# A change to a kernel

A Trainium2 kernel in Tile for eight cores. Each change is traced through the code before it is run; then its result is given, and at the end why.

## The inputs

From the reference program:

~~~python
kernel_name = 'mk_recurrent_d1_jaxref_r4_e8a0e9'
~~~

The reference program's inputs, by name, type and shape, before any split over the cores:

~~~text
L0_attn_x: bfloat16 [16, 512, 256]
L0_attn_w_in: bfloat16 [768, 256]
L0_attn_b_in: bfloat16 [768]
L0_attn_w_out: bfloat16 [256, 256]
L0_attn_b_out: bfloat16 [256]
L0_ffn_gate_w: bfloat16 [8, 256]
L0_ffn_w_gate: bfloat16 [8, 128, 256]
L0_ffn_w_up: bfloat16 [8, 128, 256]
L0_ffn_w_down: bfloat16 [8, 256, 128]
~~~

## The kernel

This version passes the check below.

~~~python
from concourse import mybir, masks, bass
from concourse.libnrt import get_dma_mask_from_physical, logical_to_physical_core_id, PhysicalAddress
CORE = ("core_a", "core_b", "hbm")
BF = mybir.dt.bfloat16
F32 = mybir.dt.float32
ALU = mybir.AluOpType
ACT = mybir.ActivationFunctionType
AX = mybir.AxisListType
SYNC = mybir.DependencyInfo(mybir.DependencyClass.Sync, mybir.DependencyReason.DATA)
FULL = 128 * 128
NT = 15
def input_shard_spec():
    return {"L0_attn_x": (CORE, None, None), "L0_ffn_w_gate": (CORE, None, None),
            "L0_ffn_w_up": (CORE, None, None), "L0_ffn_w_down": (CORE, None, None)}
def kernel(tc, ins, outs):
    nc = tc.nc
    x, out = ins["L0_attn_x"], outs[0]
    xv = x.rearrange("b (t p) d -> p (b t) d", p=128)
    ov = out.rearrange("(r b) (t p) d -> p r (b t) d", p=128, b=2)
    from contextlib import ExitStack
    with ExitStack() as es:
        const = es.enter_context(tc.sbuf_pool(name="const", bufs=1))
        work = es.enter_context(tc.sbuf_pool(name="work", bufs=2))
        ppool = es.enter_context(tc.sbuf_pool(name="pp", bufs=4))
        psA = es.enter_context(tc.psum_pool(name="psA", bufs=2))
        psB = es.enter_context(tc.psum_pool(name="psB", bufs=2))
        psM = es.enter_context(tc.psum_pool(name="psM", bufs=2))
        xs = const.tile([128, 8, 256], BF, name="xs")
        win_n = const.tile([128, 6, 256], BF, name="win_n")
        wiv = ins["L0_attn_w_in"].rearrange("(e p) d -> p e d", p=128)
        gw_n = const.tile([8, 256], BF, name="gw_n")
        we_n = const.tile([128, 6, 128], BF, name="we_n")
        wout_n = const.tile([128, 2, 256], BF, name="wout_n")
        bq_n = const.tile([128, 2], BF, name="bq_n")
        bv_n = const.tile([128, 2], BF, name="bv_n")
        bo_n = const.tile([1, 256], BF, name="bo_n")
        nc.sync.dma_start(out=xs[:, 0:2, :], in_=xv[:, 0:2, :])
        nc.scalar.dma_start(out=win_n[:, 0:4, :], in_=wiv[:, 0:4, :])
        nc.sync.dma_start(out=xs[:, 2:4, :], in_=xv[:, 2:4, :])
        nc.scalar.dma_start(out=bq_n[:], in_=ins["L0_attn_b_in"][0:256].rearrange("(e p) -> p e", p=128))
        nc.sync.dma_start(out=xs[:, 4:8, :], in_=xv[:, 4:8, :])
        nc.scalar.dma_start(out=gw_n[:], in_=ins["L0_ffn_gate_w"][:, :])
        nc.sync.dma_start(out=we_n[:, 0:2, :], in_=ins["L0_ffn_w_gate"].rearrange("o i (k d) -> i (o k) d", k=2))
        nc.scalar.dma_start(out=we_n[:, 2:4, :], in_=ins["L0_ffn_w_up"].rearrange("o i (k d) -> i (o k) d", k=2))
        nc.sync.dma_start(out=we_n[:, 4:6, :], in_=ins["L0_ffn_w_down"].rearrange("o (k p) i -> p (o k) i", p=128))
        nc.sync.dma_start(out=win_n[:, 4:6, :], in_=wiv[:, 4:6, :])
        nc.sync.dma_start(out=wout_n[:], in_=ins["L0_attn_w_out"].rearrange("(e p) d -> p e d", p=128))
        nc.sync.dma_start(out=bv_n[:], in_=ins["L0_attn_b_in"][512:768].rearrange("(e p) -> p e", p=128))
        nc.sync.dma_start(out=bo_n[:], in_=ins["L0_attn_b_out"].rearrange("(o d) -> o d", o=1))
        E = mybir.EngineType
        ms = es.enter_context(ExitStack())
        acts = ExitStack()
        acts.enter_context(tc.manual_schedule(engines={E.Activation}))
        hs = ExitStack()
        hs.enter_context(tc.manual_schedule(engines={E.DVE, E.Pool}))
        ident = const.tile([128, 128], BF, name="ident")
        masks.make_identity(nc, ident[:])
        shift = const.tile([128, 1], F32, name="shift")
        nc.vector.memset(shift[:], -64.0)
        mh = const.tile([128, 8], F32, name="mh")
        nc.vector.memset(mh[:], -0.5)
        ones = const.tile([128, 128], BF, name="ones")
        nc.vector.memset(ones[:], 1.0)
        mV = const.tile([128, 4], F32, name="mV")
        it = const.tile([128, 8], F32, name="it")
        nc.gpsimd.iota(it[:], [[1, 8]], base=-8, channel_multiplier=0, allow_small_or_imprecise_dtypes=True)
        pidx = const.tile([128, 1], mybir.dt.int32, name="pidx")
        nc.gpsimd.iota(pidx[:], [[0, 1]], base=0, channel_multiplier=1)
        hidx = const.tile([128, 1], mybir.dt.int32, name="hidx")
        nc.vector.tensor_scalar(hidx[:], pidx[:], 4, 3, ALU.logical_shift_right, ALU.bitwise_and)
        hf = const.tile([128, 1], F32, name="hf")
        nc.vector.tensor_copy(hf[:], hidx[:])
        for v in range(4):
            nc.vector.tensor_scalar(mV[:, v:v + 1], hf[:], float(v), None, ALU.is_equal)
        keep = const.tile([128, 2, 128], BF, name="keep")
        nc.gpsimd.affine_select(keep[:, 0, :], ones[:], pattern=[[1, 128]], compare_op=ALU.is_ge, fill=0.0, base=0, channel_multiplier=-1)
        nc.gpsimd.affine_select(keep[:, 1, :], ones[:], pattern=[[-1, 128]], compare_op=ALU.is_ge, fill=0.0, base=0, channel_multiplier=1)
        utri = const.tile([128, 128], BF, name="utri")
        nc.gpsimd.affine_select(utri[:], ones[:], pattern=[[1, 128]], compare_op=ALU.is_gt, fill=0.0, base=0, channel_multiplier=-1)
        k128 = const.tile([128, 8], F32, name="k128")
        nc.gpsimd.iota(k128[:], [[128, 8]], base=0, channel_multiplier=0, allow_small_or_imprecise_dtypes=True)
        jidx = const.tile([128, NT], F32, name="jidx")
        nc.gpsimd.iota(jidx[:], [[1, NT]], base=0, channel_multiplier=0, allow_small_or_imprecise_dtypes=True)
        ltri = const.tile([128, 8, 8], F32, name="ltri")
        nc.gpsimd.memset(ltri[:], 1.0)
        nc.gpsimd.affine_select(ltri[:], ltri[:], pattern=[[1, 8], [-1, 8]], compare_op=ALU.is_gt, fill=0.0, base=0, channel_multiplier=0)
        xd = nc.dram_tensor("xd", [NT * 128, 256], BF)
        yd = nc.dram_tensor("yd", [NT * 128, 256], BF)
        zt = const.tile([128, 256], BF, name="zt")
        nc.gpsimd.memset(zt[:], 0.0)
        def zero_xd():
            nc.gpsimd.dma_start(out=xd.rearrange("(j p) d -> p j d", p=128), in_=zt[:].unsqueeze(1).to_broadcast([128, NT, 256]))
        front = [0]
        def wtile(shape, dt):
            front[0] += 1
            if front[0] % 2 and ("moe" not in stored or "moe_done" in stored):
                return psM.tile(shape, dt, tag="w", name="wm")
            return psB.tile(shape, dt, tag="w", name="wb")
        stored = {}
        deferred = []
        def defer(f):
            if slots[0]:
                deferred.append(f)
            else:
                f()
        slots = [False]
        def evac(dst, src):
            nc.vector.tensor_copy(dst, src)
        stats = const.tile([128, 8, 6], F32, name="stats")
        mv = const.tile([128, 8, 2], F32, name="mv")
        rstd = const.tile([128, 8], F32, name="rstd")
        ve = const.tile([128, 8], F32, name="ve")
        xn = const.tile([128, 8, 256], BF, name="xn")
        xT = const.tile([128, 2, 8, 128], BF, name="xT")
        xnT = const.tile([128, 2, 8, 128], BF, name="xnT")
        def tposes(dst, src, p, copy):
            ps = wtile([128, 2, 2, 128], BF)
            for j in range(2):
                for dk in range(2):
                    nc.tensor.transpose(ps[:, dk, j, :], src[:, 2 * p + j, dk * 128:(dk + 1) * 128], ident[:])
            if copy is evac:
                evac(dst[:, :, 2 * p:2 * p + 2, :], ps[:])
            else:
                defer(lambda: copy(dst[:, :, 2 * p:2 * p + 2, :], ps[:]))
        def bn(p):
            for t in range(2 * p, 2 * p + 2):
                nc.vector.bn_stats(stats[:, t, :], xs[:, t, :])
        def agg(p):
            ts = slice(2 * p, 2 * p + 2)
            for t in range(2 * p, 2 * p + 2):
                nc.vector.bn_aggr(mv[:, t, :], stats[:, t, :])
            nc.vector.tensor_scalar(ve[:, ts], mv[:, ts, 1], 1e-5, None, ALU.add)
            nc.gpsimd.tensor_tensor(rstd[:, ts], ve[:, ts], mh[:, ts], ALU.pow)
        normed = set()
        def normalise(p):
            if p in normed:
                return
            normed.add(p)
            for t in range(2 * p, 2 * p + 2):
                nc.vector.tensor_scalar(xn[:, t, :], xs[:, t, :], mv[:, t, 0:1], rstd[:, t:t + 1], ALU.subtract, ALU.mult)
        def norm(p):
            normalise(p)
            tposes(xnT, xn, p, nc.scalar.copy if p < 2 else evac)
        def norm_w(t):
            if t in (4, 6):
                normalise(t // 2)
            xweight(t)
        winT = const.tile([128, 2, 6, 128], BF, name="winT")
        woT = const.tile([128, 2, 2, 128], BF, name="woT")
        bq = const.tile([128, 2], F32, name="bq")
        qT = const.tile([128, 2, 1024], BF, name="qT")
        kX = const.tile([128, 4, 2, 1024], BF, name="kX")
        v1 = const.tile([128, 8, 16, 17], BF, name="v1")
        co = const.tile([128, 256], BF, name="co")
        def win_qk():
            ps = wtile([128, 2, 4, 128], BF)
            for e in (0, 2, 1, 3):
                for dk in range(2):
                    nc.tensor.transpose(ps[:, dk, e, :], win_n[:, e, dk * 128:(dk + 1) * 128], ident[:])
            nc.scalar.copy(winT[:, :, 0:4, :], ps[:])
        def win_vo():
            ps = wtile([128, 2, 4, 128], BF)
            for e in range(2):
                for dk in range(2):
                    nc.tensor.transpose(ps[:, dk, e, :], win_n[:, 4 + e, dk * 128:(dk + 1) * 128], ident[:])
                    nc.tensor.transpose(ps[:, dk, 2 + e, :], wout_n[:, e, dk * 128:(dk + 1) * 128], ident[:])
            evac(winT[:, :, 4:6, :], ps[:, :, 0:2, :])
            evac(woT[:], ps[:, :, 2:4, :])
        kfull = const.tile([128, 2, 1024], BF, name="kfull")
        def kproj(p, et):
            sl = slice(256 * p, 256 * p + 256)
            ps = wtile([128, 256], F32)
            for dk in range(2):
                nc.tensor.matmul(ps[:], winT[:, dk, 2 + et, :], xnT[:, dk, 2 * p:2 * p + 2, :], start=dk == 0, stop=dk == 1)
            def out(copy):
                copy(kfull[:, et, sl], ps[:])
                for v in range(4):
                    nc.vector.tensor_scalar(kX[:, v, et, sl], kfull[:, et, sl], mV[:, v:v + 1], None, ALU.mult)
            if p < 2:
                defer(lambda: out(nc.scalar.copy))
            else:
                out(nc.vector.tensor_copy)
        def qproj(p, et):
            sl = slice(256 * p, 256 * p + 256)
            pq = wtile([128, 256], F32)
            for dk in range(2):
                nc.tensor.matmul(pq[:], winT[:, dk, et, :], xnT[:, dk, 2 * p:2 * p + 2, :], start=dk == 0, stop=dk == 1)
            if p < 2:
                defer(lambda: nc.scalar.activation(qT[:, et, sl], pq[:], ACT.Identity, bias=bq[:, et:et + 1]))
            else:
                nc.vector.tensor_scalar(qT[:, et, sl], pq[:], bq[:, et:et + 1], None, ALU.add)
        def qk(p, et):
            kproj(p, et)
            qproj(p, et)
        def vproj(p):
            t = 2 * p
            ps = wtile([128, 2, 256], F32)
            for j in range(2):
                for dk in range(2):
                    nc.tensor.matmul(ps[:, j, :], xnT[:, dk, t + j, :], winT[:, dk, 4:6, :], start=dk == 0, stop=dk == 1)
            src = ps[:].rearrange("p j (h c) -> p j h c", c=16)
            evac(v1[:, t:t + 2, :, 0:16], src)
        def co_row():
            ps = wtile([1, 256], F32)
            for dk in range(2):
                nc.tensor.matmul(ps[:], bv_n[:, dk:dk + 1], woT[:, dk, :, :], start=dk == 0, stop=False)
            nc.tensor.matmul(ps[:], ones[0:1, 0:1], bo_n[:], start=False, stop=True)
            nc.vector.tensor_copy(co[0:1, :], ps[:])
        cob = const.tile([128, 256], F32, name="cob")
        xnc = const.tile([128, 8, 256], BF, name="xnc")
        def co_all():
            ps = wtile([128, 256], F32)
            nc.tensor.matmul(ps[:], ones[:], co[:], start=True, stop=True)
            nc.vector.tensor_copy(cob[:], ps[:])
        def add_co(t):
            nc.gpsimd.tensor_tensor(xnc[:, t, :], xn[:, t, :], cob[:], ALU.add)
            with_co.add(t)
        with_co = set()
        xw = const.tile([128, 8, 256], BF, name="xw")
        rw = const.tile([128, 8], F32, name="rw")
        slot = const.tile([128, 8], mybir.dt.uint32, name="slot")
        eid = const.tile([128, NT], mybir.dt.int32, name="eid")
        R8 = [128, 8, 8]
        gwT = const.tile([128, 2, 8], BF, name="gwT")
        def gw_t():
            psg = wtile([128, 2, 8], BF)
            for dk in range(2):
                nc.tensor.transpose(psg[:, dk, :], gw_n[:, dk * 128:(dk + 1) * 128], ident[0:8, 0:8])
            evac(gwT[:], psg[:])
        def routing():
            lg = wtile([128, 9, 8], F32)
            for t in range(8):
                for dk in range(2):
                    nc.tensor.matmul(lg[:, t, :], xT[:, dk, t, :], gwT[:, dk, :], start=dk == 0, stop=dk == 1)
            for dk in range(2):
                nc.tensor.matmul(lg[:, 8, :], ones[:], gwT[:, dk, :], start=dk == 0, stop=dk == 1)
            G = const.tile([128, 8], F32, name="G")
            nc.vector.tensor_copy(G[:], lg[:, 8, :])
            yield 0
            with tc.high_priority():
                L = const.tile(R8, F32, name="L")
                nc.vector.tensor_tensor(L[:], G[:].unsqueeze(1).to_broadcast(R8), mv[:, :, 0:1].to_broadcast(R8), ALU.mult)
                nc.vector.tensor_tensor(L[:], lg[:, 0:8, :], L[:], ALU.subtract)
                top = const.tile([128, 8], F32, name="top")
                nc.vector.tensor_reduce(top[:], L[:], AX.X, ALU.max)
                eq = const.tile(R8, F32, name="eq")
                nc.vector.tensor_tensor(eq[:], L[:], top[:].unsqueeze(2).to_broadcast(R8), ALU.is_equal)
                nc.vector.tensor_tensor(eq[:], eq[:], it[:].unsqueeze(1).to_broadcast(R8), ALU.mult)
                first = const.tile([128, 8], F32, name="first")
                nc.vector.tensor_reduce(first[:], eq[:], AX.X, ALU.min)
                oh = const.tile(R8, BF, name="oh")
                nc.vector.tensor_tensor(oh[:], it[:].unsqueeze(1).to_broadcast(R8), first[:].unsqueeze(2).to_broadcast(R8), ALU.is_equal)
                rk = wtile([128, 9, 8], F32)
                nc.tensor.matmul(rk[:, 0:8, :], utri[:], oh[:], start=True, stop=False, skip_group_check=True)
                for t in range(8):
                    if t == 0:
                        nc.tensor.matmul(rk[:, 8, :], ones[:], oh[:, 0, :], start=False, stop=False, skip_group_check=True)
                        nc.tensor.matmul(rk[:, 1:8, :], ones[:], oh[:, 0:1, :].to_broadcast([128, 7, 8]), start=False, stop=False, skip_group_check=True)
                    else:
                        nc.tensor.matmul(rk[:, t + 1:9, :], ones[:], oh[:, t:t + 1, :].to_broadcast([128, 8 - t, 8]), start=False, stop=t == 7, skip_group_check=True)
                z = const.tile([128, 8], F32, name="z")
                nc.vector.tensor_tensor(z[:], top[:], rstd[:], ALU.mult)
                tot = const.tile([128, 8], F32, name="tot")
                nc.vector.tensor_copy(tot[:], rk[:, 8, :])
                tmp = const.tile(R8, F32, name="tmp")
                nc.vector.tensor_tensor(tmp[:], tot[:].unsqueeze(2).to_broadcast(R8), k128[:].unsqueeze(1).to_broadcast(R8), ALU.is_gt)
                ce = const.tile([128, 8], F32, name="ce")
                nc.vector.tensor_reduce(ce[:], tmp[:], AX.X, ALU.add)
                nc.vector.tensor_tensor(tmp[:], ltri[:], ce[:].unsqueeze(1).to_broadcast(R8), ALU.mult)
                be = const.tile([128, 8], F32, name="be")
                nc.vector.tensor_reduce(be[:], tmp[:], AX.X, ALU.add)
                b128 = const.tile([128, 8], F32, name="b128")
                nc.vector.tensor_scalar(b128[:], be[:], 128.0, None, ALU.mult)
                tmp2 = const.tile(R8, F32, name="tmp2")
                nc.vector.tensor_tensor(tmp2[:], rk[:, 0:8, :], b128[:].unsqueeze(1).to_broadcast(R8), ALU.add)
                nc.vector.tensor_tensor(tmp2[:], tmp2[:], oh[:], ALU.mult)
                sf = const.tile([128, 8], F32, name="sf")
                nc.vector.tensor_reduce(sf[:], tmp2[:], AX.X, ALU.add)
                nc.vector.tensor_copy(slot[:], sf[:])
                nc.vector.tensor_tensor(be[:], be[:], ce[:], ALU.add)
                R15 = [128, NT, 8]
                tmp3 = const.tile(R15, F32, name="tmp3")
                nc.vector.tensor_tensor(tmp3[:], jidx[:].unsqueeze(2).to_broadcast(R15), be[:].unsqueeze(1).to_broadcast(R15), ALU.is_ge)
                ef = const.tile([128, NT], F32, name="ef")
                nc.vector.tensor_reduce(ef[:], tmp3[:], AX.X, ALU.add)
                nc.vector.tensor_scalar(eid[:], ef[:], 7.0, None, ALU.min)
            yield 3
            nc.scalar.activation(rw[:], z[:], ACT.Tanh, scale=0.5)
            nc.vector.tensor_scalar(rw[:], rw[:], 0.5, 0.5, ALU.mult, ALU.add)
        scat = []
        def xweight(t):
            nc.vector.tensor_scalar(xw[:, t, :], xn[:, t, :], rw[:, t:t + 1], None, ALU.mult)
        def scatter(t):
            i = nc.gpsimd.indirect_dma_start(out=xd[:, :], out_offset=bass.IndirectOffsetOnAxis(ap=slot[:, t:t + 1], axis=0), in_=xw[:, t, :], in_offset=None)
            for p in scat:
                tc.declare_no_dep(i.ins, p.ins.name, reason="slots are unique")
            scat.append(i)
        wmine = const.tile([128, 768], BF, name="wmine")
        wall = const.tile([128, 8, 768], BF, name="wall")
        def wexp():
            ps = wtile([128, 6, 128], BF)
            for i in range(6):
                nc.tensor.transpose(ps[:, i, :], we_n[:, i, :], ident[:])
            def share():
                evac(wmine[:].rearrange("p (i c) -> p i c", c=128), ps[:])
                with tc.collective(replica_groups=[list(range(8))], shared_outs=[wall[:]], sems=1) as cc:
                    cc.remote_dma_broadcast_einops(wall[:], wmine[:], remote_sem=cc.sems[0], repeat="R p f -> S p R f")
                    cc.wait_inc(cc.sems[0], 16, acquire=[wall[:]])
            share()
        xsrt = const.tile([128, NT, 256], BF, name="xsrt")
        ysil = const.tile([128, NT, 256], BF, name="ysil")
        gt = const.tile([128, 8, 256], BF, name="gt")
        groups = [(0, 4), (4, 8), (8, 12), (12, 15)]
        regs = {}
        def moe_load():
            for g0, g1 in groups:
                ld = nc.sync.dma_start(out=xsrt[:, g0:g1, :], in_=xd[g0 * 128:g1 * 128, :].rearrange("(j p) d -> p j d", p=128))
                for p in scat:
                    tc.add_manual_dep(ld.ins, p.ins.name, SYNC, reason="sorted rows")
            _, vals = nc.values_load_multi_w_load_instructions(eid[0:1, 0:NT], engines=[mybir.EngineType.PE], min_val=0, max_val=7,
                                                               skip_runtime_bounds_check_because="clamped to 0..7 above")
            for j in range(NT):
                regs[j] = vals[j]
        pairs = [(j, min(j + 2, NT)) for j in range(0, NT, 2)]
        live = {}
        def moe_t(p):
            g0, g1 = pairs[p]
            n = g1 - g0
            ps = psB.tile([128, 2, 2, 128], BF, tag="w", name="wt")
            for j in range(n):
                for dk in range(2):
                    nc.tensor.transpose(ps[:, dk, j, :], xsrt[:, g0 + j, dk * 128:(dk + 1) * 128], ident[:])
            xsT = live[p, "x"] = work.tile([128, 2, 2, 128], BF, tag="xsT", name="xsT")
            evac(xsT[:, :, 0:n, :], ps[:, :, 0:n, :])
        def moe_gu(p):
            g0, g1 = pairs[p]
            gu = live[p, "gu"] = psM.tile([128, 2, 2, 128], F32, tag="w", name="gu")
            xsT = live.pop((p, "x"))
            for j in range(g1 - g0):
                for i in range(2):
                    for dk in range(2):
                        o = 256 * i + 128 * dk
                        nc.tensor.matmul(gu[:, i, j, :], wall[:, bass.ds(regs[g0 + j], 1), o:o + 128], xsT[:, dk, j, :], start=dk == 0, stop=dk == 1)
        def moe_h(p):
            g0, g1 = pairs[p]
            n = g1 - g0
            gu = live.pop((p, "gu"))
            th = work.tile([128, 2, 128], F32, tag="th")
            nc.scalar.activation(th[:, 0:n, :], gu[:, 0, 0:n, :], ACT.Tanh, scale=0.5)
            hh = live[p, "h"] = work.tile([128, 2, 128], BF, tag="hh", bufs=3, name="hh")
            nc.vector.scalar_tensor_tensor(th[:, 0:n, :], th[:, 0:n, :], 1.0, gu[:, 0, 0:n, :], ALU.add, ALU.mult)
            nc.vector.tensor_tensor(hh[:, 0:n, :], th[:, 0:n, :], gu[:, 1, 0:n, :], ALU.mult)
        def moe_y(p):
            g0, g1 = pairs[p]
            hh = live.pop((p, "h"))
            yp = live[p, "y"] = psM.tile([128, 2, 256], F32, tag="w", name="yp")
            for j in range(g1 - g0):
                nc.tensor.matmul(yp[:, j, :], hh[:, j, :], wall[:, bass.ds(regs[g0 + j], 1), 512:768], start=True, stop=True)
        def moe_s(p):
            g0, g1 = pairs[p]
            n = g1 - g0
            yp = live.pop((p, "y"))
            ty = work.tile([128, 2, 256], F32, tag="ty")
            nc.scalar.activation(ty[:, 0:n, :], yp[:, 0:n, :], ACT.Tanh, scale=0.25)
            nc.vector.scalar_tensor_tensor(ysil[:, g0:g1, :], ty[:, 0:n, :], 1.0, yp[:, 0:n, :], ALU.add, ALU.mult)
            if p % 2:
                g0 -= 2
                nc.sync.dma_start(out=yd[g0 * 128:g1 * 128, :].rearrange("(j p) d -> p j d", p=128), in_=ysil[:, g0:g1, :])
        def moe_pipe():
            n = len(pairs)
            for k in range(2 * n + 5):
                for f, at in ((moe_s, 6), (moe_h, 3), (moe_y, 5), (moe_gu, 2), (moe_t, 0)):
                    if k >= at and (k - at) % 2 == 0 and (k - at) // 2 < n:
                        f((k - at) // 2)
                yield
        def gather(t):
            nc.gpsimd.indirect_dma_start(out=gt[:, t, :], out_offset=None, in_=yd[:, :], in_offset=bass.IndirectOffsetOnAxis(ap=slot[:, t:t + 1], axis=0))
        NCH = 8
        mine = const.tile([128, NCH, 256], BF, name="mine")
        recv = [const.tile([128, 8, 1, 256], BF, name=f"recv{i}") for i in range(NCH)]
        P = {}
        ops = [(b, kt, et, v) for b in range(2) for kt in range(4) for et in range(2) for v in range(4)]
        PS = {}
        def span(kt):
            return max(kt - 1, 0), min(kt + 2, 4)
        def score(i):
            b, kt, et, v = ops[i]
            g0, g1 = span(kt)
            n = (g1 - g0) * 128
            ps = PS[i] = psA.tile([128, 2, 512], F32, tag="s", name="s")
            for j in range(2):
                r = 64 * j
                nc.tensor.matmul(ps[:, j, 0:n], kX[r:r + 64, v, et, b * 512 + kt * 128:b * 512 + kt * 128 + 128],
                                 qT[r:r + 64, et, b * 512 + g0 * 128:b * 512 + g1 * 128], start=True, stop=True)
        def expo(i, on_dve):
            b, kt, et, v = ops[i]
            g0, g1 = span(kt)
            n = (g1 - g0) * 128
            if (b, kt) not in P:
                P[(b, kt)] = ppool.tile([128, 16, 384], BF, tag="P", name="P")
            Pt = P[(b, kt)]
            h0 = et * 8 + v
            off = (g0 - (kt - 1)) * 128
            nc.scalar.activation(Pt[:, h0:h0 + 5:4, off:off + n], PS.pop(i)[:, :, 0:n], ACT.Exp, bias=shift[:, 0:1], scale=0.25)
            each = (b, kt, et) in ((1, 2, 1), (1, 3, 1))
            if each:
                blk = Pt[:, h0:h0 + 5:4, 0:128]
                with tc.high_priority():
                    nc.vector.tensor_tensor(blk, blk, keep[:, 0:1, :].to_broadcast([128, 2, 128]), ALU.mult)
            if v == 3:
                hs = slice(et * 8, et * 8 + 8)
                for side in range(2):
                    if kt == 3 * side or (each and side == 0):
                        continue
                    blk = Pt[:, hs, 256 * side:256 * side + 128]
                    if on_dve:
                        with tc.high_priority() if i >= 47 and not each else ExitStack():
                            nc.vector.tensor_tensor(blk, blk, keep[:, side:side + 1, :].to_broadcast([128, 8, 128]), ALU.mult)
                    else:
                        sg = 2 * side - 1
                        nc.gpsimd.affine_select(blk, blk, pattern=[[0, 8], [-sg, 128]], compare_op=ALU.is_ge, fill=0.0, base=0, channel_multiplier=sg)
        sbuf_s = const.tile([128, 8, 256], BF, name="sbuf_s")
        ctxs = {}
        rds = const.tile([128, 8, 16], F32, name="rds")
        flags = const.tile([128, 8], F32, name="flags")
        def check_rows(cc):
            cl = work.tile([128, 8, 16], F32, tag="sg", name="cl")
            nc.vector.tensor_scalar(cl[:], rds[:], 1e-33, 1e31, ALU.max, ALU.min)
            nc.vector.tensor_tensor(cl[:], cl[:], rds[:], ALU.is_equal)
            cb = const.tile([128, 1], BF, name="cb")
            with nc.allow_low_precision(reason="counts up to 128"):
                nc.vector.tensor_reduce(cb[:], cl[:], AX.XY, ALU.add)
            yield
            pf = psB.tile([128, 1], F32, tag="w", name="pf")
            nc.tensor.matmul(pf[:], ones[:], cb[:], start=True, stop=True)
            fm = const.tile([128, 1], F32, name="fm")
            nc.scalar.copy(fm[:], pf[:])
            cc.remote_dma_broadcast_einops(flags[:], fm[:], remote_sem=cc.sems[NCH], repeat="R p f -> S p (R f)")
            cc.wait_inc(cc.sems[NCH], 16, acquire=[flags[:]])
        def fallback():
            st = ppool.tile([128, 16, 384], BF, tag="P", name="st")
            kf, qf, vf, mf, xf = st[:, 0:8, :], st[:, 8, 0:256], st[:, 9:12, 0:272], st[:, 12, :], st[:, 13, 0:256]
            fb = ppool.tile([128, 16, 384], BF, tag="P", name="fb")
            mk = fb[:, 14:16, :].rearrange("p a b -> p (a b)")
            nc.vector.memset(mk[:, 128:512], 0.0)
            nc.vector.memset(mk[:, 0:128], -1e30)
            nc.vector.memset(mk[:, 512:640], -1e30)
            for d in (1, 3):
                sg = 2 - d
                nc.gpsimd.affine_select(mk[:, 128 * d:128 * d + 128], mk[:, 128 * d:128 * d + 128], pattern=[[sg, 128]],
                                        compare_op=ALU.is_ge, fill=-1e30, base=0, channel_multiplier=-sg)
            with tc.For_i(0, 2) as b, tc.For_i(0, 2) as half:
                for j2 in range(2):
                    tq = b * 4 + half * 2 + j2
                    k0 = b * 512 + half * 128
                    nc.vector.tensor_copy(qf.rearrange("p (e q) -> p e q", e=2), qT[:, :, bass.ds(b * 512 + half * 256 + j2 * 128, 128)])
                    nc.vector.tensor_copy(kf.rearrange("p (v e) k -> p v e k", e=2), kX[:, :, :, bass.ds(k0, 384)])
                    nc.vector.tensor_copy(vf, v1[:, bass.ds(b * 4 + half, 3), :, :].rearrange("p t h c -> p t (h c)"))
                    nc.vector.tensor_copy(mf, mk[:, bass.ds((2 - j2) * 128 - half * 128, 384)])
                    nc.vector.tensor_copy(xf.unsqueeze(1), xn[:, bass.ds(tq, 1), :])
                    cp = psM.tile([128, 16, 17], F32, tag="w", name="fcp")
                    for g in range(8):
                        et, v = g // 4, g % 4
                        ps = psA.tile([128, 2, 512], F32, tag="s", name="fs")
                        for j in range(2):
                            r = 64 * j
                            nc.tensor.matmul(ps[:, j, 0:384], qf[r:r + 64, et * 128:et * 128 + 128], kf[r:r + 64, 2 * v + et, :], start=True, stop=False)
                        for j in range(2):
                            nc.tensor.matmul(ps[:, j, 0:384], ident[:], mf, start=False, stop=True)
                        mx = work.tile([128, 2], F32, tag="rd", name="mx")
                        nc.vector.tensor_reduce(mx[:], ps[:, :, 0:384], AX.X, ALU.max)
                        nc.vector.tensor_scalar(mx[:], mx[:], -0.25, None, ALU.mult)
                        pq = fb[:, 4 * (g % 2):4 * (g % 2) + 2, :]
                        for j in range(2):
                            nc.scalar.activation(pq[:, j, :], ps[:, j, 0:384], ACT.Exp, bias=mx[:, j:j + 1], scale=0.25)
                        pt = psB.tile([128, 2, 3, 128], BF, tag="w", name="fpt")
                        pk = fb[:, 4 * (g % 2) + 2:4 * (g % 2) + 4, :]
                        for j in range(2):
                            for k in range(3):
                                nc.tensor.transpose(pt[:, j, k, :], pq[:, j, k * 128:(k + 1) * 128], ident[:])
                        nc.vector.tensor_copy(pk, pt[:].rearrange("p j k c -> p j (k c)"))
                        for j in range(2):
                            h = et * 8 + v + 4 * j
                            for k in range(3):
                                nc.tensor.matmul(cp[:, h, :], pk[:, j, k * 128:(k + 1) * 128], vf[:, k, 17 * h:17 * h + 17], start=k == 0, stop=k == 2)
                    rd = work.tile([128, 16], F32, tag="fr", name="fr")
                    nc.vector.reciprocal(rd[:], cp[:, :, 16])
                    ctx = work.tile([128, 16, 16], BF, tag="ctx", name="ctx")
                    nc.vector.tensor_tensor(ctx[:], cp[:, :, 0:16], rd[:].unsqueeze(2).to_broadcast([128, 16, 16]), ALU.mult)
                    cf = ctx[:].rearrange("p a b -> p (a b)")
                    pc = psB.tile([128, 2, 128], BF, tag="w", name="fpc")
                    for dk in range(2):
                        nc.tensor.transpose(pc[:, dk, :], cf[:, dk * 128:(dk + 1) * 128], ident[:])
                    cT = work.tile([128, 2, 128], BF, tag="cT")
                    nc.vector.tensor_copy(cT[:], pc[:])
                    po = psB.tile([128, 256], F32, tag="w", name="fpo")
                    nc.tensor.matmul(po[:], ident[:], xf, start=True, stop=False)
                    nc.tensor.matmul(po[:], ones[:], co[:], start=False, stop=False)
                    for dk in range(2):
                        nc.tensor.matmul(po[:], cT[:, dk, :], woT[:, dk, :, :], start=False, stop=dk == 1)
                    sg = work.tile([128, 1, 256], F32, tag="sg", name="fsg")
                    nc.vector.scalar_tensor_tensor(sg[:], po[:].unsqueeze(1), 0.25, gt[:, bass.ds(tq, 1), :], ALU.mult, ALU.mult)
                    nc.vector.tensor_tensor(mine[:, bass.ds(tq, 1), :], sg[:], xs[:, bass.ds(tq, 1), :], ALU.add)
            with tc.collective(replica_groups=[list(range(8))], shared_outs=[r[:] for r in recv], sems=NCH) as cc:
                for t in range(8):
                    send(cc, t)
        def weigh(t, cp):
            rd = rds[:, t, :]
            nc.vector.reciprocal(rd, cp[:, :, 16])
            ctx = ctxs[t] = work.tile([128, 16, 16], BF, tag="ctx", name="ctx")
            nc.vector.tensor_tensor(ctx[:], cp[:, :, 0:16], rd.unsqueeze(2).to_broadcast([128, 16, 16]), ALU.mult)
        def pv(t, cp, heads):
            b, qt = t // 4, t % 4
            kts = [k for k in (qt - 1, qt, qt + 1) if 0 <= k < 4]
            for h in heads:
                for k in kts:
                    o = (qt - (k - 1)) * 128
                    nc.tensor.matmul(cp[:, h, :], P[(b, k)][:, h, o:o + 128], v1[:, b * 4 + k, h, :], start=k == kts[0], stop=k == kts[-1])
        def finish_a(t):
            cp = wtile([128, 16, 17], F32)
            pv(t, cp, range(8))
            yield 0
            pv(t, cp, range(8, 16))
            weigh(t, cp)
            yield 1
        def out_bias(t, po):
            if t in with_co:
                nc.tensor.matmul(po[:], ident[:], xnc[:, t, :], start=True, stop=False)
            else:
                nc.tensor.matmul(po[:], ident[:], xn[:, t, :], start=True, stop=False)
                nc.tensor.matmul(po[:], ones[:], co[:], start=False, stop=False)
        def finish_b(t, po=None):
            cf = ctxs[t][:].rearrange("p a b -> p (a b)")
            ps = wtile([128, 2, 128], BF)
            for dk in range(2):
                nc.tensor.transpose(ps[:, dk, :], cf[:, dk * 128:(dk + 1) * 128], ident[:])
            cT = work.tile([128, 2, 128], BF, tag="cT")
            (nc.vector.tensor_copy if po is None else nc.scalar.copy)(cT[:], ps[:])
            yield 1
            if po is None:
                po = wtile([128, 256], F32)
                out_bias(t, po)
            for dk in range(2):
                nc.tensor.matmul(po[:], cT[:, dk, :], woT[:, dk, :, :], start=False, stop=dk == 1)
            if t < SPLIT and not (t in gathered and now[0] >= gathered[t] + 6):
                nc.vector.tensor_scalar(sbuf_s[:, t, :], po[:], 0.25, None, ALU.mult)
                stored[t] = 1
            else:
                combine(t, po[:])
            yield
        done = {}
        gathered = {}
        def send(cc, i):
            (nc.scalar if i >= 6 else nc.sync).dma_start(out=ov[:, 0, i, :], in_=mine[:, i, :])
            for arm in tc.SwitchCoreId([mybir.EngineType.Pool, mybir.EngineType.SP]):
                rank = arm.logical % 8
                base = arm.logical - rank
                phys = [logical_to_physical_core_id(base + r, arm.node_id_4, trn_type="TRN2") for r in range(8)]
                if rank == 0:
                    cc.wait_entry_barrier(synchronizes=[recv[i][:]])
                    inc = sum(bin(get_dma_mask_from_physical(phys[r], phys[0])).count("1") for r in range(1, 8))
                    cc.wait_inc(cc.sems[i], inc, acquire=[recv[i][:]])
                    nc.sync.dma_start(out=ov[:, 1:8, i, :], in_=recv[i][:, 1:8, 0, :])
                else:
                    pa = PhysicalAddress.from_phys(phys[0], node_id=arm.node_id_4)
                    cc.remote_dma(recv[i][:, rank, :, :], mine[:, i:i + 1, :], remote_sem=cc.sems[i], pid=pa.pnc,
                                  routing_id=pa.rid, dma_engine_mask=get_dma_mask_from_physical(phys[rank], phys[0]))
        def combine(t, po=None):
            sg = work.tile([128, 256], BF, tag="sgb")
            if po is None:
                nc.vector.tensor_tensor(sg[:], sbuf_s[:, t, :], gt[:, t, :], ALU.mult)
            else:
                nc.vector.scalar_tensor_tensor(sg[:], po, 0.25, gt[:, t, :], ALU.mult, ALU.mult)
            nc.vector.tensor_tensor(mine[:, t, :], sg[:], xs[:, t, :], ALU.add)
            done[t] = now[0]
        SPLIT = 6
        now = [0]
        def one(cost, f, *a):
            f(*a)
            yield cost
        def both(t):
            yield from finish_a(t)
            yield from finish_b(t)
        with ms:
            r = routing()
            bn(0)
            agg(0)
            win_qk()
            bn(1)
            tposes(xT, xs, 0, nc.scalar.copy)
            norm(0)
            agg(1)
            tposes(xT, xs, 1, nc.scalar.copy)
            nc.gpsimd.tensor_copy(bq[:], bq_n[:])
            zero_xd()
            bn(2)
            agg(2)
            bn(3)
            agg(3)
            qk(0, 0)
            gw_t()
            normalise(1)
            tposes(xT, xs, 2, nc.scalar.copy)
            tposes(xT, xs, 3, nc.scalar.copy)
            nc.gpsimd.memset(v1[:, :, :, 16:17], 1.0)
            nc.gpsimd.memset(co[:], 0.0)
            score(0)
            score(1)
            next(r)
            hs.close()
            acts.close()
            def route():
                yield from r
            state = dict(routed=None, loaded=None, moe=None)
            sent = []
            def route_then_note():
                yield from route()
                state["routed"] = now[0]
            def moe_all():
                stored["moe"] = 1
                yield from moe_pipe()
                state["moe"] = now[0]
                stored["moe_done"] = 1
            def piece(f, *a):
                f(*a)
                yield 0
            def pieces(*fs):
                for f in fs:
                    f[0](*f[1:])
                    yield 0
            bg = [(0, pieces((kproj, 0, 1), (qproj, 0, 1), (norm, 1), (kproj, 1, 0), (qproj, 1, 0), (kproj, 1, 1), (qproj, 1, 1), (wexp,), (win_vo,), (vproj, 0), (vproj, 1), (co_row,), (co_all,), (norm, 2), (norm, 3), (kproj, 2, 0), (qproj, 2, 0), (qproj, 3, 0))), (0, route_then_note())]
            bg += [(18, both(0)), (0, pieces((kproj, 2, 1), (qproj, 2, 1), (qproj, 3, 1), (kproj, 3, 0), (kproj, 3, 1))),
                   (26, both(1)), (0, pieces((vproj, 2), (vproj, 3))), (34, both(2)), (34, both(3)), (50, both(4)), (57, both(5))]
            moe_q = [(0, moe_all())]
            class Chains:
                def __init__(self, queue, width):
                    self.queue, self.width, self.active = queue, width, []
                def step(self, i):
                    while True:
                        while len(self.active) < self.width and self.queue and self.queue[0][0] <= i:
                            self.active.append([i, self.queue.pop(0)[1]])
                        for c in self.active:
                            if c[0] <= i:
                                break
                        else:
                            return False
                        self.active.remove(c)
                        self.active.append(c)
                        try:
                            c[0] = i + 1 + (next(c[1]) or 0)
                            return True
                        except StopIteration:
                            self.active.remove(c)
                def left(self):
                    return bool(self.queue or self.active)
            bgs, moes = Chains(bg, 2), Chains(moe_q, 1)
            cc = None
            slots[0] = True
            for i in range(64):
                now[0] = i
                expo(i, (state["routed"] is not None and state["loaded"] is None) or (state["moe"] is not None and i < state["moe"] + 14) or i >= 47)
                for f in deferred:
                    f()
                deferred.clear()
                if i + 2 < 64:
                    score(i + 2)
                if state["routed"] is not None and i > state["routed"] and len(scat) < 8:
                    norm_w(len(scat))
                    scatter(len(scat))
                    if len(scat) == 8:
                        moe_load()
                        state["loaded"] = i
                elif state["moe"] is not None and i > state["moe"] and len(gathered) < 8:
                    t = len(gathered)
                    gather(t)
                    gathered[t] = i
                if state["loaded"] is not None and i > state["loaded"] and len(with_co) < 6:
                    add_co(2 + len(with_co))
                if state["loaded"] is not None and i >= state["loaded"] + 11:
                    moes.step(i)
                bgs.step(i)
                if i < 8:
                    bgs.step(i)
                for t in range(SPLIT):
                    if t in stored and t not in done and t in gathered and i >= gathered[t] + 7:
                        combine(t)
                        break
                if i == 61:
                    cps = {t: wtile([128, 16, 17], F32) for t in (7, 6)}
                    pv(7, cps[7], range(8))
                if i == 62:
                    pv(6, cps[6], range(8))
                if cc is None and state["loaded"] is not None:
                    cc = ms.enter_context(tc.collective(replica_groups=[list(range(8))], shared_outs=[r[:] for r in recv] + [flags[:]], sems=NCH + 1))
                for t in range(8):
                    if t in done and t not in sent and i >= done[t] + 4:
                        send(cc, t)
                        sent.append(t)
                        break
            i = 64
            while moes.left():
                moes.step(i)
                i += 1
            for t in range(len(gathered), 8):
                gather(t)
            while bgs.left():
                bgs.step(i)
                i += 1
            for t in range(SPLIT):
                if t not in done:
                    combine(t)
            for t in range(6):
                if t not in sent:
                    send(cc, t)
            last = (8, 12, 9, 13, 10, 14, 11, 15)
            with tc.manual_schedule(engines={E.DVE, E.PE}):
                pt = psA.tile([128, 2, 512], F32, tag="s", name="po")
                po = {t: pt[:, 7 - t, 0:256] for t in (7, 6)}
                fin = {t: finish_b(t, po=po[t]) for t in (7, 6)}
                chk = check_rows(cc)
                pv(7, cps[7], last)
                weigh(7, cps[7])
                out_bias(7, po[7])
                pv(6, cps[6], last)
                weigh(6, cps[6])
                next(fin[7])
                out_bias(6, po[6])
                next(chk)
                next(fin[7])
                next(fin[6])
                for _ in chk:
                    pass
                send(cc, 7)
                next(fin[6])
                send(cc, 6)
        low = const.tile([1, 1], F32, name="low")
        nc.vector.tensor_reduce(low[:], flags[0:1, :], AX.X, ALU.min)
        good = const.tile([1, 1], mybir.dt.int32, name="good")
        nc.vector.tensor_copy(good[:], low[:])
        count = nc.values_load(good[0:1, 0:1], min_val=0, max_val=128 * 128, skip_runtime_bounds_check_because="a count of 128 x 128 rows")
        with tc.If(count < FULL, name="fallback"):
            fallback()
~~~

## The check

Each version is built for the chip and then run in the instruction-level simulator with its race detector on. The run must end, and the outputs must be finite and agree with the reference within bounds. A version can fail by a data race, a semaphore race, a deadlock, NaN or inf, wrong values, a read of memory that it has not written, or a refusal by the build. The simulator fills memory that was never written with NaN and refuses most reads of bytes that still belong to an earlier tile. Tile gives a tile its slot at its first write; tiles of one tag take their slots in the order in which the code first writes them, while other ready work may be reordered; a deadlock over slots is found when the kernel is built.

## Change 1, to the kernel above

~~~diff
--- before.py
+++ after.py
@@ -212,10 +212,12 @@
             ps = wtile([128, 256], F32)
             nc.tensor.matmul(ps[:], ones[:], co[:], start=True, stop=True)
             nc.vector.tensor_copy(cob[:], ps[:])
+            cob_slot.append(now[0])
         def add_co(t):
             nc.gpsimd.tensor_tensor(xnc[:, t, :], xn[:, t, :], cob[:], ALU.add)
             with_co.add(t)
         with_co = set()
+        cob_slot = []
         xw = const.tile([128, 8, 256], BF, name="xw")
         rw = const.tile([128, 8], F32, name="rw")
         slot = const.tile([128, 8], mybir.dt.uint32, name="slot")
@@ -628,8 +630,8 @@
                 for f in fs:
                     f[0](*f[1:])
                     yield 0
-            bg = [(0, pieces((kproj, 0, 1), (qproj, 0, 1), (norm, 1), (kproj, 1, 0), (qproj, 1, 0), (kproj, 1, 1), (qproj, 1, 1), (wexp,), (win_vo,), (vproj, 0), (vproj, 1), (co_row,), (co_all,), (norm, 2), (norm, 3), (kproj, 2, 0), (qproj, 2, 0), (qproj, 3, 0))), (0, route_then_note())]
-            bg += [(18, both(0)), (0, pieces((kproj, 2, 1), (qproj, 2, 1), (qproj, 3, 1), (kproj, 3, 0), (kproj, 3, 1))),
+            bg = [(0, pieces((kproj, 0, 1), (qproj, 0, 1), (norm, 1), (kproj, 1, 0), (qproj, 1, 0), (kproj, 1, 1), (qproj, 1, 1), (wexp,), (win_vo,), (vproj, 0), (vproj, 1), (co_row,), (norm, 2), (norm, 3), (kproj, 2, 0), (qproj, 2, 0), (qproj, 3, 0))), (0, route_then_note())]
+            bg += [(18, both(0)), (0, pieces((kproj, 2, 1), (qproj, 2, 1), (qproj, 3, 1), (co_all,), (kproj, 3, 0), (kproj, 3, 1))),
                    (26, both(1)), (0, pieces((vproj, 2), (vproj, 3))), (34, both(2)), (34, both(3)), (50, both(4)), (57, both(5))]
             moe_q = [(0, moe_all())]
             class Chains:
@@ -674,7 +676,7 @@
                     t = len(gathered)
                     gather(t)
                     gathered[t] = i
-                if state["loaded"] is not None and i > state["loaded"] and len(with_co) < 6:
+                if state["loaded"] is not None and cob_slot and i > cob_slot[0] and len(with_co) < 6:
                     add_co(2 + len(with_co))
                 if state["loaded"] is not None and i >= state["loaded"] + 11:
                     moes.step(i)
~~~

### Trace

1. Hunks in order.
 - `co_all`: appends `now[0]` to a Python list after the copy into `cob`. No device instruction is added.
 - `cob_slot = []`: a new name in the kernel body.
 - `bg`: `(co_all,)` leaves the first chain, after `(co_row,)`, and joins the second, between `(qproj, 3, 1)` and `(kproj, 3, 0)`. This touches one PSUM tile of tag "w", `cob`, and the psM/psB alternation of `front[0]`.
 - The `add_co` gate: `i > state["loaded"]` becomes `cob_slot and i > cob_slot[0]`. This touches when `xnc` and `with_co` fill.

2. Names. `co_all` runs only inside the slot loop, after `cob_slot = []` and `now = [0]` have executed. Closure lookup therefore succeeds, and the list is empty until `co_all` runs.

3. First chain and routing, by hand. `Chains` has width 2. At i=0 the first `bgs.step` runs `kproj(0,1)`; the second runs routing up to `yield 3`, due again at 4. The first chain then advances one piece per slot, because after each its due slot is i+1. At i=4 routing ends and `routed`=4. Scatters go at i=5..12, so `loaded`=12; none of this depends on the moved piece. `co_row` is index 11, slot 11. Now `norm(2)` is slot 12, `norm(3)` 13, then `kproj(2,0)`, `qproj(2,0)`, `qproj(3,0)` at 14, 15, 16. The chain ends at 17; the queue head `(18, both(0))` holds until 18.

4. Second chain. i=18: `both(0)` first half. 19: `kproj(2,1)`. 20: second half and `weigh`. 21: `qproj(2,1)`. 22: `finish_b` transposes. 23: `qproj(3,1)`. 24: end of `finish_b(0)`. 25: `co_all`, so `cob_slot[0]`=25. 26: `kproj(3,0)`. 28: `kproj(3,1)`, with `both(1)` interleaved from 27.

5. Does `add_co` read `cob` before its write is traced? The gate opens at i=26, after `nc.vector.tensor_copy(cob[:], ps[:])` at 25. The calls fall at 26..31 for t=2..7. `xn[:, t, :]` was written for all eight t by `normalise`: before the loop for t=0..3, and for t=4..7 since `loaded` needs eight `norm_w` calls. Tile tracks the DVE-to-Pool dependency on `cob`, and Pool touches only SBUF here. The read has its writer on every trip.

6. Does `co_all` at 25 have its sources? `co` is zeroed by the Pool memset before the loop, and row 0 is written in `co_row` at slot 11. `ones` is constant. The later readers of `co` only read.

7. Can `out_bias` see `xnc` partly filled, or bias added twice? It tests `t in with_co`, appended only after the Pool add is traced. t=0 and t=1 never enter and take the `ones`/`co` matmul. `both(2)` starts at 34, `out_bias(2)` is later still, and `with_co` is complete at 31. Tiles 2..7 use the same branch as with the early gate. Values match either way.

8. Is `kX` late for a score after the shift of `kproj(3,·)`? `score(i + 2)` reaches op 48 (b=1, kt=2, the first to read keys of p=3) at i=46; the writes are at 26 and 28. Op 32 (i=30) reads p=2, et=0, written at 14 and 15; op 36 (i=34) needs et=1, done at 21. Op 40 (i=38) needs `qT` of p=3, done at 16 and 23. A comfortable margin in each.

9. Does `vproj` still precede its readers? The chain ends at 30; `vproj(2)` is 30 and `vproj(3)` 32. `both(4)` waits for 50; `both(2)` and `both(3)` belong to b=0 and read tiles 0..3.

10. Could the PSUM rotation deadlock? From slot 12 to 22 the psM/psB parity flips. The open tile there is `cp` of `both(0)`, slots 18 to 20, with only `kproj(2,1)`'s tile between, in the other pool; two buffers each suffice. Deferred evacuations apply only to p<2, earlier than slot 12. From 23, `"moe" in stored` forces psB, so `co_all` takes psB: [128,256] F32 is 1024 bytes, inside one 2 KiB bank, and its only reader follows at once. `moe_t`'s tiles likewise have their reader in the same call. psM goes to `gu` and `yp`, and every earlier psM tile had its reader traced by 22. No cycle forms.

11. After 25 `front[0]` has its old count. `moe_pipe` runs k=0..20 at 23..43, and `state["moe"]`=44. `wtile` alternates again, and the two `cps` at 61 land as they did. Gathers at 45..52 and sends keep their slots; no semaphore is touched. The collective opened at the end of slot 12 now encloses `co_all`, an ordinary matmul and copy, as it encloses the later projections.

12. Matmul flags: `start=True, stop=True` on its own tile, one bank. The Trainium skill says `first_mm` clears only that bank's bits, and two live tiles do not share a bank, so no neighbour's accumulation is cut.

13. Weighing: no fault was found. The riskiest new access is the read of `cob` in `add_co`, closed by `i > cob_slot[0]`. The forecast is a pass.

Verdict before the run: it passes the check (chance of passing: 95 in 100).

### Result

The version passed the check.

## Why change 1 passed

A near version read memory that it had not written, or went out of bounds:

~~~text
concourse.bass_interp.WorkerFailure: Worker process crashed during simulation: 1 (exit code 1), 2 (exit code 1), 3 (exit code 1), 4 (exit code 1), 5 (exit code 1), 6 (exit code 1), 7 (exit code 1), 8 (exit code 1)
Worker 1 raised RuntimeError: Attempt to read data for sbuf tensor cob_190 (id: 44) accessed memory that's uninitialized
(The other workers' errors are in this exception's `raised`, and on stderr.)
~~~

From that version to this one:

~~~diff
--- before.py
+++ after.py
@@ -213,8 +213,10 @@
             nc.tensor.matmul(ps[:], ones[:], co[:], start=True, stop=True)
             nc.vector.tensor_copy(cob[:], ps[:])
+            cob_slot.append(now[0])
         def add_co(t):
             nc.gpsimd.tensor_tensor(xnc[:, t, :], xn[:, t, :], cob[:], ALU.add)
             with_co.add(t)
         with_co = set()
+        cob_slot = []
         xw = const.tile([128, 8, 256], BF, name="xw")
         rw = const.tile([128, 8], F32, name="rw")
@@ -675,5 +677,5 @@
                     gather(t)
                     gathered[t] = i
-                if state["loaded"] is not None and i > 22 and len(with_co) < 6:
+                if state["loaded"] is not None and cob_slot and i > cob_slot[0] and len(with_co) < 6:
                     add_co(2 + len(with_co))
                 if state["loaded"] is not None and i >= state["loaded"] + 11:
~~~

The weak point is the read of `cob` in `add_co`. The change moves its only writer, `co_all`, from the first chain to the second.

Counting `Chains` with width 2: the first chain now runs 17 pieces in slots 0 to 16. The second alternates with `both(0)`: `kproj(2,1)` at 19, `qproj(2,1)` at 21, `qproj(3,1)` at 23, `co_all` at 25.

In each slot the `add_co` line stands before `bgs.step(i)`. `cob_slot and i > cob_slot[0]` therefore first opens at 26, and the six adds fall at 26 to 31, all traced after `nc.vector.tensor_copy(cob[:], ps[:])`. Tile then orders the Pool read behind that write. `xnc` is complete before `both(2)` may start at 34, so `out_bias` uses it for tiles 2 to 7.

The near version has the same `bg` but a constant, `i > 22`. Its adds begin at 23, so by this count those of 23, 24 and 25 are traced before `co_all`. Tile has no earlier write to depend on there. The message, an uninitialized read of `cob_190`, fits exactly that. The deciding rule comes from the code's trace order and the message: a dependency reaches back only to a write already traced.

On a chip. No chip run of this version is shown, and a pass in the simulator leaves that open.

The trace in hindsight. The forecast was right. Steps 4 and 5 decided it: `co_all` at slot 25, the gate open from 26, adds at 26 to 31. A recount of the chains, the scatters at 5 to 12, `loaded`=12, the pipe at 23 to 43 and the gathers at 45 to 52 gives the same numbers. One sentence of step 11 is false, without effect on the forecast: after slot 25 `front[0]` does not yet have its old count. The rest of the second chain and `vproj` now come later, so slot for slot the count stays one below the old one through 32, except after slot 28, where the two are equal, and equals it from 33; in those slots `wtile` takes psB whatever the parity. The pass settles, for the simulator, the doubts over the shifted psM/psB parity and the later `kproj(3,0)` and `kproj(3,1)`. The near version's message confirms that `co_all` is traced after the first add its gate admits, at 23. No step rested on left-out lines.

To carry over. When a producer is moved later in a software-interleaved schedule, recount the slot in which it is traced and check that the consumer's gate opens after it; a gate set by the producer itself holds where a guessed slot number may not.
